# A change to a kernel

A Trainium2 kernel in raw Bass. Each change is traced through the code before it is run; then its result is given, and at the end why.

## The inputs

From the reference program:

~~~python
kernel_name = 'mk_seq_preln_d2_jaxref_r8_2072d0'
~~~

The reference program's inputs, by name, type and shape:

~~~text
L0_attn_X: float32 [1, 2048, 128]
L0_attn_W_in: float32 [128, 4096]
L0_attn_b_in: float32 [4096]
L0_attn_W_out: float32 [1024, 128]
L0_attn_b_out: float32 [128]
L0_ffn_w_gate: float32 [352, 128]
L0_ffn_w_up: float32 [352, 128]
L0_ffn_w_down: float32 [128, 352]
L1_attn_wq: float32 [1024, 128]
L1_attn_bq: float32 [1024]
L1_attn_wk: float32 [1024, 128]
L1_attn_bk: float32 [1024]
L1_attn_wv: float32 [1024, 128]
L1_attn_bv: float32 [1024]
L1_attn_wo: float32 [128, 1024]
L1_attn_bo: float32 [128]
L1_ffn_w_freq_real: float32 [128, 128]
L1_ffn_w_freq_imag: float32 [128, 128]
L1_ffn_bias: float32 [128]
~~~

## The kernel

This version passes the check below. Parts that the changes do not touch are left out, as marked.

~~~python
import numpy as np
import concourse.bass as bass
from concourse import mybir
from collections import deque
from contextlib import ExitStack
F32 = mybir.dt.float32
F32R = mybir.dt.float32r
BF16 = mybir.dt.bfloat16
ALU = mybir.AluOpType
ACT = mybir.ActivationFunctionType
AX = mybir.AxisListType
P = 128
T = 2048
E = 128
HEADS = 16
DH = 64
TILES = T // P
QB = 512
BLOCKS = T // QB
# ... lines 20 to 35 left out
def layer_norm(nc, ctx, x, xnT, identity, name):
    xn = ctx.enter_context(nc.sbuf_tensor(f"{name}_xn", [P, TILES, E], F32))
    stats = ctx.enter_context(nc.sbuf_tensor(f"{name}_stats", [P, TILES, 6], F32))
    moments = ctx.enter_context(nc.sbuf_tensor(f"{name}_moments", [P, TILES, 2], F32))
    std = ctx.enter_context(nc.sbuf_tensor(f"{name}_std", [P, TILES], F32))
    rstd = ctx.enter_context(nc.sbuf_tensor(f"{name}_rstd", [P, TILES], F32))
    eps = ctx.enter_context(nc.sbuf_tensor(f"{name}_eps", [P, 1], F32))
    if xnT is not None:
# ... lines 44 to 51 left out
    with nc.Block() as block:
        @block.vector
        def _(dve):
            dve.memset(eps[:, :], LN_EPS)
            for t in range(TILES):
                dve.bn_stats(stats[:, t, :], x[:, t, :]).then_inc(have_stats, 1)
            for t in range(TILES):
# ... lines 59 to 63 left out
            for t in range(TILES):
# ... lines 65 to 67 left out
        def _(act):
            act.wait_ge(have_moments, TILES)
            act.activation(std[:, :], moments[:, :, 1], ACT.Sqrt, bias=eps[:, 0:1]).then_inc(have_std, 1)
            if xnT is not None:
                for b in range(BLOCKS):
                    act.wait_ge(have_flipped, 4 * b + 4)
                    act.activation(xnT[:, b * QB:(b + 1) * QB], flipped[:, b % 2, :], ACT.Copy).then_inc(copied, 1)
        if xnT is not None:
            @block.tensor
            def _(pe):
                for t in range(TILES):
# ... lines 79 to 82 left out
                    pe.transpose(flipped[:, b % 2, (t % 4) * P:(t % 4 + 1) * P], xn[:, t, :],
                                 identity[:, :]).then_inc(have_flipped, 1)
    return xn
def distance_attention(nc, ctx, x, xnT, pairs_in, pairs_out, table_in, k_store):
    def sb(name, shape, dt=F32):
        return ctx.enter_context(nc.sbuf_tensor(f"da_{name}", shape, dt))
    def ps(name, shape):
        return ctx.enter_context(nc.psum_tensor(f"da_{name}", shape, F32))
    def sem(name):
        return ctx.enter_context(nc.semaphore(f"da_{name}"))
    EPS = 1e-4
    STEPS = PAIRS * BLOCKS
    UNITS = TILES
    TOTAL = STEPS * UNITS
# ... lines 97 to 104 left out
    k_both = sb("k_both", [P, 2, 2, T], F32R)
    q_high = sb("q_high", [P, 2, 2, QB], F32R)
    q_low = sb("q_low", [P, 2, 2, QB], F32R)
    values = sb("values", [P, 2, TILES, P])
# ... lines 109 to 116 left out
    ones = sb("ones", [P, DH])
# ... lines 118 to 124 left out
    zeroed = sem("zeroed")
    primed = sem("primed")
# ... lines 127 to 158 left out
    def pieces_of(s):
        p, j = divmod(s, BLOCKS)
        found = {}
        if s >= 2:
            found[4], found[11], found[13] = ("D", s - 2), ("G", s - 2), ("O", s - 2)
# ... lines 164 to 169 left out
    for piece in ahead():
# ... lines 171 to 178 left out
    def _(sp):
        def load_w(p):
            sp.dma_start(head_w[:, p % 2, :], pairs_in[p]).then_inc(loaded_w[p % 2], 16)
        def load_o(p):
            sp.dma_start(head_o[:, p % 2, :], pairs_out[p]).then_inc(loaded_o[p % 2], 16)
# ... lines 184 to 186 left out
        def store_k_top(p, b):
            cols = slice(b * QB, (b + 1) * QB)
            sp.wait_ge(k_rounded, p * BLOCKS + b + 1)
            for half in range(2):
                rows = slice(half * DH, (half + 1) * DH)
                for kind in range(2):
                    sp.dma_start(k_store[p % 2, rows, half, kind, cols],
                                 top[rows, :].bitcast(F32)).then_inc(k_stored[b], 16)
        def store_k_rest(p, b):
            cols = slice(b * QB, (b + 1) * QB)
            wait_used(("K", p, b))
            for half in range(2):
                other = slice((1 - half) * DH, (2 - half) * DH)
                sp.dma_start(k_store[p % 2, other, half, 0, cols],
                             rest[half * DH:(half + 1) * DH, :].bitcast(F32)).then_inc(k_stored[b], 16)
        def store_k_aux(p, b):
            cols = slice(b * QB, (b + 1) * QB)
            wait_used(("NK", p, b))
            for half in range(2):
                rows = slice((1 - half) * DH, (1 - half) * DH + AUX)
                sp.dma_start(k_store[p % 2, rows, half, 1, cols],
                             aux[rows, :].bitcast(F32)).then_inc(k_stored[b], 16)
        def load_k(p, b):
            cols = slice(b * QB, (b + 1) * QB)
# ... lines 211 to 213 left out
            sp.dma_start(k_both[:, :, 0, cols].bitcast(F32), k_store[p % 2, :, :, 0, cols]).then_inc(k_loaded[b], 16)
            sp.dma_start(k_both[0:DH + AUX, 0, 1, cols].bitcast(F32),
                         k_store[p % 2, 0:DH + AUX, 0, 1, cols]).then_inc(k_loaded[b], 16)
            sp.dma_start(k_both[0:AUX, 1, 1, cols].bitcast(F32),
                         k_store[p % 2, 0:AUX, 1, 1, cols]).then_inc(k_loaded[b], 16)
            sp.dma_start(k_both[DH:P, 1, 1, cols].bitcast(F32),
                         k_store[p % 2, DH:P, 1, 1, cols]).then_inc(k_loaded[b], 16)
        def move_q_top(s):
            sp.wait_ge(q_rounded, s + 1)
            for half in range(2):
                for to in range(2):
                    sp.dma_start(q_high[to * DH:(to + 1) * DH, s % 2, half, :].bitcast(F32),
                                 top[half * DH:(half + 1) * DH, :].bitcast(F32)).then_inc(q_loaded[s % 2], 16)
        def move_q_rest(s):
            wait_used(("Q", s))
            for half in range(2):
                rows = slice(half * DH, (half + 1) * DH)
                sp.dma_start(q_low[rows, s % 2, half, :].bitcast(F32),
                             rest[rows, :].bitcast(F32)).then_inc(q_loaded[s % 2], 16)
        def move_q_aux(s):
            wait_used(("NQ", s))
            for half in range(2):
                rows = slice((1 - half) * DH, (1 - half) * DH + AUX)
                sp.dma_start(q_low[rows, s % 2, half, :].bitcast(F32),
# ... lines 238 to 242 left out
        sp.wait_ge(primed, 1)
# ... lines 244 to 251 left out
        for s in range(STEPS):
            p, j = divmod(s, BLOCKS)
            more = p + 1 < PAIRS
            if j == 2 and 1 <= p < PAIRS - 1:
                wait_used(("O", (p - 1) * BLOCKS + 3))
# ... lines 257 to 278 left out
    def _(pe):
# ... lines 280 to 284 left out
        def project(piece, weight, b):
            out, full = claim(piece)
            pe.matmul(out, weight, xnT[:, b * QB:(b + 1) * QB], start=True, stop=True).then_inc(full, 1)
        def project_v(piece, p, b):
            out, full = claim(piece)
            for i in range(4):
                t = 4 * b + i
                last = pe.matmul(out[:, i * P:(i + 1) * P], xnT[:, t * P:(t + 1) * P],
# ... lines 293 to 297 left out
        def total(piece, t):
            out, full = claim(piece)
            pe.wait_ge(summed, (t + 1) * UNITS)
            for half in range(2):
                last = pe.matmul(out[half * DH:(half + 1) * DH, :], ones[:, :],
# ... lines 303 to 312 left out
        def run_piece(piece):
# ... lines 314 to 332 left out
            elif kind == "D":
# ... lines 334 to 340 left out
        def distances(s, c):
# ... lines 342 to 349 left out
            keys = slice(c * P, (c + 1) * P)
            for half in range(2):
                out = scores[:, g % 2, half * QB:(half + 1) * QB]
                pe.matmul(out, k_both[:, half, 0, keys], q_high[:, s % 2, half, :], start=True, stop=False)
                last = pe.matmul(out, k_both[:, half, 1, keys], q_low[:, s % 2, half, :], start=False, stop=True)
            last.then_inc(scored, 1)
        def mix(u):
# ... lines 357 to 365 left out
            for half in range(2):
                rows = slice(half * DH, (half + 1) * DH)
# ... lines 368 to 371 left out
        pe.wait_ge(primed, 1)
        pe.wait_ge(loaded_t, 16)
        for piece in ahead():
            run_piece(piece)
        for s in range(STEPS + 2):
            for c in range(UNITS):
                g = s * UNITS + c
                if g < TOTAL:
                    distances(s, c)
                if 0 <= g - LAG < TOTAL:
# ... lines 382 to 385 left out
    def _(act):
        act.wait_ge(primed, 1)
        spans = 0
        for b in range(TOTAL // BATCH):
# ... lines 390 to 406 left out
    def _(pool):
        pool.memset(k_both[DH:P, 0, 1, :].bitcast(F32), 0.0)
        pool.memset(q_low[DH:P, :, 0, :].bitcast(F32), 0.0).then_inc(zeroed, 1)
        pool.wait_ge(zeroed, 1)
        pool.memset(k_both[0:DH, 1, 1, :].bitcast(F32), 0.0)
        pool.memset(q_low[0:DH, :, 1, :].bitcast(F32), 0.0).then_inc(zeroed, 1)
        pool.wait_ge(zeroed, 2)
        pool.memset(ones[:, :], 1.0)
        pool.memset(eps[:, :], EPS).then_inc(primed, 1)
        for u in range(TOTAL):
# ... lines 417 to 420 left out
            if c == 1:
                if t >= 2:
                    bank, n = bank_of(("D", t - 2))
                    pool.wait_ge(side_full[bank], n + 1)
                pool.tensor_tensor(total, weights[:, (u - 1) % RING, :], weights[:, u % RING, :],
                                   ALU.add).then_inc(summed, 2)
            elif c >= 2:
                pool.wait_ge(summed, u)
                pool.tensor_tensor(total, total, weights[:, u % RING, :], ALU.add).then_inc(summed, 1)
    @block.vector
    def _(dve):
# ... lines 432 to 437 left out
        def keys_high(p, b):
            out, _ = wait_full(("K", p, b))
# ... lines 440 to 446 left out
            dve.tensor_scalar(full[:, :], out, bias(p, OFF_BK), None, ALU.add).then_inc(k_copied, 1)
            dve.tensor_scalar(top[:, :], out, bias(p, OFF_BK), None, ALU.add).then_inc(k_rounded, 1)
        def keys_rest(p, b):
            out, free = wait_full(("K", p, b))
            dve.wait_ge(k_copied, p * BLOCKS + b + 1)
            dve.scalar_tensor_tensor(square[:, :], out, bias(p, OFF_BK), full[:, :], ALU.add,
                                     ALU.mult).then_inc(k_squared, 1)
            dve.wait_ge(k_rounded, p * BLOCKS + b + 1)
            dve.scalar_tensor_tensor(rest[:, :], out, bias(p, OFF_BK), top[:, :].bitcast(F32), ALU.add,
                                     ALU.subtract).then_inc(free, 1)
        def queries_high(s):
            out, _ = wait_full(("Q", s))
# ... lines 459 to 465 left out
            dve.tensor_scalar(full[:, :], out, bias(s // BLOCKS, OFF_BQ), None, ALU.add).then_inc(q_copied, 1)
            dve.tensor_scalar(top[:, :], out, bias(s // BLOCKS, OFF_BQ), None, ALU.add).then_inc(q_rounded, 1)
        def queries_rest(s):
            out, free = wait_full(("Q", s))
            dve.wait_ge(q_copied, s + 1)
            dve.scalar_tensor_tensor(square[:, :], out, bias(s // BLOCKS, OFF_BQ), full[:, :], ALU.add,
                                     ALU.mult).then_inc(q_squared, 1)
            dve.wait_ge(q_rounded, s + 1)
            dve.scalar_tensor_tensor(rest[:, :], out, bias(s // BLOCKS, OFF_BQ), top[:, :].bitcast(F32), ALU.add,
                                     ALU.subtract).then_inc(free, 1)
        rounds = 0
        def rank_four(piece, add, keep):
# ... lines 478 to 480 left out
            dve.tensor_scalar(square[:, :].bitcast(F32R), out, add, None, ALU.add).then_inc(aux_rounded, 1)
            dve.wait_ge(aux_rounded, rounds)
            dve.scalar_tensor_tensor(aux[:, :], square[:, :], keep, out, ALU.mult,
                                     ALU.add).then_inc(free, 1)
        def value(p, b):
# ... lines 486 to 488 left out
            row = head_w[:, p % 2, OFF_BV:OFF_BV + P].unsqueeze(1).broadcast_to([P, 4, P])
            dve.tensor_tensor(values[:, p % 2, 4 * b:4 * b + 4, :], out.rearrange("p (t d) -> p t d", t=4), row,
                              ALU.add).then_inc(free, 1)
# ... lines 492 to 498 left out
        def denominator(t):
            out, free = wait_full(("D", t))
            if t:
                o_bank, o_n = bank_of(("O", t - 1))
                dve.wait_ge(side_free[o_bank], o_n + 1)
            dve.tensor_scalar(scaled[:, :], out, EPS, None, ALU.add).then_inc(free, 1)
        def invert(t, i):
            if i == 0:
                bank, n = bank_of(("D", t))
                dve.wait_ge(side_free[bank], n + 1)
            cols = slice(i * P, (i + 1) * P)
            dve.reciprocal(scaled[:, cols], scaled[:, cols]).then_inc(rden_done, 1)
        def apply_gate(t):
# ... lines 512 to 516 left out
            dve.scalar_tensor_tensor(scaled[:, :], out, head_o[:, t // BLOCKS % 2, E + P:E + P + 1], scaled[:, :],
                                     ALU.add, ALU.mult).then_inc(free, 1)
        def add_out(t):
            j = t % BLOCKS
            out, free = wait_full(("O", t))
            rows = x[:, 4 * j:4 * j + 4, :]
            dve.tensor_tensor(rows, rows, out.rearrange("p (t e) -> p t e", t=4), ALU.add).then_inc(free, 1)
        dve.wait_ge(primed, 1)
# ... lines 525 to 564 left out
def fp4_feed_forward(nc, ctx, x, xn, gate_in, up_in, down_in, identity):
    def sb(name, shape, dt=F32):
        return ctx.enter_context(nc.sbuf_tensor(f"ff_{name}", shape, dt))
    def ps(name, shape):
        return ctx.enter_context(nc.psum_tensor(f"ff_{name}", shape, F32))
    def sem(name):
        return ctx.enter_context(nc.semaphore(f"ff_{name}"))
    PAIRS = TILES // 2
# ... lines 573 to 583 left out
    x_q = sb("x_q", [P, TILES, E])
# ... lines 585 to 599 left out
    loaded = sem("loaded")
# ... lines 601 to 619 left out
    for c in range(BLOCKS):
        jobs.append((P, 4 * E, flat(xn[:, 4 * c:4 * c + 4, :]), flat(x_q[:, 4 * c:4 * c + 4, :])))
    FIRST_HIDDEN = len(jobs)
    for i in range(PAIRS):
        jobs.append((P, widest, flat(hidden[:, i % 2, :, :]), flat(hidden_q[:, i % 2, :, :])))
    def source_ready(engine, n):
        if n < FIRST_HIDDEN:
            engine.wait_ge(loaded, 48)
# ... lines 628 to 631 left out
    def spread(t, parts, slot, width):
        n = width // FP4_BLOCK
        return t[0:parts, slot, 0:n].unsqueeze(2).broadcast_to([parts, n, FP4_BLOCK])
    @block.sync
    def _(sp):
        sp.dma_start(gate_w[:, :, :], gate_in.rearrange("(c p) e -> p c e", p=CHUNK)).then_inc(loaded, 16)
        sp.dma_start(up_w[:, :, :], up_in.rearrange("(c p) e -> p c e", p=CHUNK)).then_inc(loaded, 16)
        sp.dma_start(down_w[:, :], down_in).then_inc(loaded, 16)
    @block.vector
    def _(dve):
# ... lines 642 to 647 left out
        def levels(n):
            parts, width, source, _ = jobs[n]
# ... lines 650 to 666 left out
            then(dve.scalar_tensor_tensor(out, over, FP4_MIDDLES[5], out, ALU.is_gt, ALU.add))
            then(dve.scalar_tensor_tensor(out, over, FP4_MIDDLES[4], out, ALU.is_gt, ALU.add))
            then(dve.tensor_scalar(out, out, 2.0, None, ALU.mult))
            for middle in FP4_MIDDLES[3:0:-1]:
                then(dve.scalar_tensor_tensor(out, over, middle, out, ALU.is_gt, ALU.add))
            dve.scalar_tensor_tensor(out, over, FP4_MIDDLES[0], out, ALU.is_gt, ALU.add).then_inc(levelled, 1)
        for n in range(FIRST_HIDDEN):
            levels(n)
        for i in range(PAIRS + 1):
# ... lines 676 to 683 left out
            if i >= 1:
                dve.wait_ge(down_ready, i)
                rows = x[:, 2 * (i - 1):2 * i, :]
                dve.tensor_tensor(rows, rows, downed[:, :, 0:E], ALU.add).then_inc(added, 1)
    @block.gpsimd
    def _(pool):
        for n, (parts, width, _, result) in enumerate(jobs):
# ... lines 691 to 701 left out
    def _(act):
        def magnitudes(n):
            parts, width, source, _ = jobs[n]
# ... lines 705 to 718 left out
        for n, (out, parts, width) in enumerate(((gate_t[:, :], P, INNER), (up_t[:, :], P, INNER),
# ... lines 720 to 722 left out
            act.activation(out, turned[0:parts, n % 2, 0:width], ACT.Copy).then_inc(turned_free, 1)
        magnitudes(6)
        for c in range(BLOCKS):
            act.wait_ge(turned_full, 3 + c + 1)
            act.activation(x_t[:, c * QB:(c + 1) * QB], turned[:, (3 + c) % 2, :], ACT.Copy).then_inc(turned_free, 1)
        swish(0)
        magnitudes(FIRST_HIDDEN)
        for i in range(PAIRS):
# ... lines 731 to 736 left out
            act.activation(hidden_t[:, i % 2, :, :], turned[0:CHUNK, :, :], ACT.Copy).then_inc(turned_free, 1)
    @block.tensor
    def _(pe):
        def turn(n, sources, out, parts):
            if n >= 2:
                pe.wait_ge(turned_free, n - 1)
            for i, source in enumerate(sources):
                last = pe.transpose(out(i), source, identity[0:parts, 0:parts])
# ... lines 745 to 756 left out
        for i in range(PAIRS + 1):
# ... lines 758 to 770 left out
            if i >= 1:
# ... lines 772 to 774 left out
                for t in range(2):
                    for c in range(CHUNKS):
                        last = pe.transpose(turned[0:CHUNK, t, c * P:(c + 1) * P],
                                            hidden_q[:, j % 2, t, c * CHUNK:(c + 1) * CHUNK], identity[:, :])
                last.then_inc(turned_full, 1)
                pe.wait_ge(turned_free, TURNS_BEFORE + j + 1)
                if j >= 1:
                    pe.wait_ge(added, j)
                for t in range(2):
                    for c in range(CHUNKS):
# ... lines 785 to 791 stand in the diff
        return ctx.enter_context(nc.psum_tensor(f"ca_{name}", shape, F32))
    def sem(name):
        return ctx.enter_context(nc.semaphore(f"ca_{name}"))
    RING = 8
    BANKS = 2
    SLOTS = 4
    LAG = 2
    FINDS = 2
    SIDES = 3
    SCALE = float(DH) ** -0.5
    STEPS = PAIRS * BLOCKS
# ... lines 803 to 805 left out
    rotary = sb("rotary", [P, 2, T])
    masks = sb("masks", [P, 2 * P], BF16)
    identity_b = sb("identity_b", [P, P], BF16)
    k_both = sb("k_both", [P, 2, 2, 2, T], F32R)
    q_high = sb("q_high", [P, SLOTS, 2, QB], F32R)
    q_low = sb("q_low", [P, SLOTS, 2, QB], F32R)
    values = sb("values", [P, 2, TILES, P])
    weights = sb("weights", [P, RING, 2, QB])
    sums = sb("sums", [P, 2, 2, QB])
    part = sb("part", [P, QB])
    top = sb("top", [P, QB], F32R)
    rest = sb("rest", [P, QB], F32R)
    aux = sb("aux", [8, P], F32R)
    outputs = sb("outputs", [P, 2, QB])
    maxima = sb("maxima", [P, 2, 2, 4, BLOCKS])
    highest = sb("highest", [P, 2, 2, 4])
    ones = sb("ones", [P, DH])
    zeros = sb("zeros", [P, 1])
    scores = ps("scores", [P, BANKS, QB])
# ... lines 825 to 834 stand in the diff
    weighed = sem("weighed")
    mixing = sem("mixing")
    summed = sem("summed")
    copied = sem("copied")
    side_full = [sem(f"side_full{i}") for i in range(SIDES)]
    side_free = [sem(f"side_free{i}") for i in range(SIDES)]
    found_full = sem("found_full")
    found_free = sem("found_free")
# ... lines 843 to 853 left out
    TOTAL = first[STEPS]
    step_of = [t for t in range(STEPS) for _ in range(first[t], first[t + 1])]
    spans = [0.1 + 0.5 * min(4, first[t + 1] - g) for t in range(STEPS) for g in range(first[t], first[t + 1])]
    starts = [sum(spans[:g]) for g in range(TOTAL + 1)]
# ... lines 858 to 862 left out
    PE_COST = {"KA": 1.0, "KB": 1.0, "QA": 1.0, "QB": 1.0, "V": 1.2, "M": 0.4, "X": 0.27, "D": 1.0, "O": 1.2}
    DVE_COST = {"KA": 0.8, "KB": 1.5, "QA": 0.8, "QB": 1.5, "V": 0.8, "M": 0.0, "X": 0.7, "D": 0.0, "O": 0.8}
    HELD = {"KB": 4.5, "QB": 4.5, "M": 0.8, "D": 4.5}
# ... lines 866 to 869 left out
    def merge(one, other):
        total = [max(1e-9, sum(weight(piece) for piece in stream)) for stream in (one, other)]
        done, at, merged = [0.0, 0.0], [0, 0], []
        while at[0] < len(one) or at[1] < len(other):
            which = 0 if at[1] == len(other) or at[0] < len(one) and done[0] * total[1] <= done[1] * total[0] else 1
            piece = (one, other)[which][at[which]]
            merged.append(piece)
# ... lines 877 to 879 left out
    def prepared():
# ... lines 881 to 884 left out
        due, latest = [], starts[TOTAL]
        for piece in reversed(pieces):
            latest = min(latest - weight(piece) / RATE, starts[max(0, first[piece[1]] - LAG)] - AHEAD.get(piece[0], 17.0))
            due.append(latest)
        return list(zip(pieces, reversed(due)))
    def arranged():
        rotations, searches, program = deque(), deque(), []
        for piece, due in prepared():
            (rotations if piece[0] in HEAVY else searches).append((piece, due))
        now, vector, finds, banks = 0.0, 0.0, deque([0.0] * FINDS), deque([0.0] * SIDES)
        moved = {}
        def put(piece):
            nonlocal now, vector
            kind = piece[0]
            now = max(now, (finds if kind == "X" else banks).popleft())
            now += PE_COST[kind]
            if DVE_COST[kind]:
                vector = max(vector, now + 0.2) + DVE_COST[kind]
            until = max(vector if DVE_COST[kind] else now, now) + HELD.get(kind, 0.2)
            (finds if kind == "X" else banks).append(until)
            if kind == "QB":
                moved[piece[1]] = until + 3.0
            program.append(("P", piece))
        def prepare(t):
            while rotations and rotations[0][0][1] <= t:
                put(rotations.popleft()[0])
            while searches and searches[0][0][1] <= t:
                put(searches.popleft()[0])
        prepare(0)
        program += [("S", g) for g in range(LAG)]
        later = deque()
        for g in range(TOTAL + 8):
            for atom in ("A", "S"):
                h = g if atom == "A" else g + LAG
                if h < TOTAL:
                    if atom == "S" and where(h)[3] == 0:
                        prepare(step_of[h])
# ... lines 922 to 931 stand in the diff
                        put(rotations.popleft()[0])
                for _ in range(2):
                    if not searches or searches[0][1] > main:
                        break
                    piece = searches[0][0]
                    if moved.get(piece[1], 1e9) > now or (finds if piece[0] == "X" else banks)[0] > now:
                        break
# ... lines 939 to 946 stand in the diff
        t = step_of[g]
        u = g - first[t]
        p, j = divmod(t, BLOCKS)
        return t, p, j, u, max(0, u - 4 * j) * P
    def needed(atom, what, piece):
        if atom == "A":
            return False
        if atom == "S":
            return where(what)[3] == 0 and piece[1] <= step_of[what] and piece[0] in ("KB", "QB", "M")
        if next_in_bank(piece) == what or what[0] == "O" and piece == ("D", what[1]):
# ... lines 957 to 962 left out
    for atom, piece in program:
# ... lines 964 to 974 left out
    def _(sp):
        def load_w(p):
            sp.dma_start(head_w[:, p % 2, :], pairs_in[p]).then_inc(loaded_w[p % 2], 16)
        def load_o(p):
            sp.dma_start(head_o[:, p % 2, :], pairs_out[p]).then_inc(loaded_o[p % 2], 16)
# ... lines 980 to 982 left out
        def half(h):
            return slice(h * DH, (h + 1) * DH)
        def move_keys(t):
            p, j = divmod(t, BLOCKS)
            cols = slice(j * QB, (j + 1) * QB)
            sp.wait_ge(rounded, 2 * t + 1)
            for h in range(2):
                for kind in range(2):
                    sp.dma_start(k_both[half(h), p % 2, h, kind, cols].bitcast(F32),
                                 top[half(h), :].bitcast(F32)).then_inc(top_moved[0], 16)
            wait_used(("KB", t))
            for h in range(2):
                sp.dma_start(k_both[half(1 - h), p % 2, h, 0, cols].bitcast(F32),
                             rest[half(h), :].bitcast(F32)).then_inc(rest_moved[0], 16)
        def move_queries(t):
            sp.wait_ge(rounded, 2 * t + 2)
            for h in range(2):
                for to in range(2):
                    sp.dma_start(q_high[half(to), t % SLOTS, h, :].bitcast(F32),
                                 top[half(h), :].bitcast(F32)).then_inc(top_moved[1], 16)
            wait_used(("QB", t))
            for h in range(2):
                sp.dma_start(q_low[half(h), t % SLOTS, h, :].bitcast(F32),
                             rest[half(h), :].bitcast(F32)).then_inc(rest_moved[1], 16)
        def move_maxima(t):
            wait_used(("M", t))
            for h in range(2):
# ... lines 1010 to 1022 stand in the diff
            kind, t = piece[0:2]
            if kind == "KB":
                move_keys(t)
            elif kind == "QB":
                move_queries(t)
            elif kind == "V" and t % BLOCKS == BLOCKS - 1 and t // BLOCKS + 2 < PAIRS:
                wait_used(("V", t))
                wait_used(("QB", t))
# ... lines 1031 to 1033 left out
            elif kind == "O" and t % BLOCKS == BLOCKS - 1 and t // BLOCKS + 2 < PAIRS:
                wait_used(("O", t))
                load_o(t // BLOCKS + 2)
    @block.tensor
    def _(pe):
# ... lines 1039 to 1046 left out
        def project(piece, col):
            p, j = divmod(piece[1], BLOCKS)
            out, full = claim(piece)
            pe.matmul(out, head_w[:, p % 2, col:col + P], xnT[:, j * QB:(j + 1) * QB],
                      start=True, stop=True).then_inc(full, 1)
        def project_v(piece):
            p, j = divmod(piece[1], BLOCKS)
            out, full = claim(piece)
            for i in range(4):
                c = 4 * j + i
                last = pe.matmul(out[:, i * P:(i + 1) * P], xnT[:, c * P:(c + 1) * P],
                                 head_w[:, p % 2, CA_V:CA_V + P], start=True, stop=True)
            last.then_inc(full, 1)
        def find_maxima(piece):
            t, m = piece[1:]
# ... lines 1062 to 1067 stand in the diff
                    pe.wait_ge(top_moved[kind], 16 * TOP_MOVES * (t + 1))
            if n >= FINDS:
                pe.wait_ge(found_free, n - FINDS + 1)
            diagonal = at + many == 4 * j + i + 1
            out = found[:, n % FINDS, :]
            last = pe.matmul(out[:, 0:many * P], q_high[:, t % SLOTS, h, i * P:(i + 1) * P],
                             k_both[:, p % 2, h, 0, at * P:(at + many) * P], start=True, stop=not diagonal)
            if diagonal:
                last = pe.matmul(out[:, (many - 1) * P:many * P], identity_b[:, :], masks[:, P:2 * P],
                                 start=False, stop=True)
            last.then_inc(found_full, 1)
        def spread_maxima(piece):
            t = piece[1]
            pe.wait_ge(top_done, t + 1)
            out, full = claim(piece)
            pe.matmul(out[0:8, 0:P], highest[:, t % 2, :, :].rearrange("p h i -> p (h i)"), minus_identity[:, :],
                      start=True, stop=True).then_inc(full, 1)
# ... lines 1085 to 1090 stand in the diff
                                 start=True, stop=True)
            last.then_inc(full, 1)
        def project_out(piece):
            t = piece[1]
            wait_used(("D", t))
            if t % BLOCKS == 0:
                pe.wait_ge(loaded_o[t // BLOCKS % 2], 16 * (t // BLOCKS // 2 + 1))
            out, full = claim(piece)
            for i in range(4):
                last = pe.matmul(out[:, i * P:(i + 1) * P], outputs[:, t % 2, i * P:(i + 1) * P],
                                 head_o[:, t // BLOCKS % 2, :], start=True, stop=True)
            last.then_inc(full, 1)
        def run_piece(piece):
# ... lines 1104 to 1118 left out
            elif kind == "M":
                spread_maxima(piece)
            elif kind == "D":
                total(piece)
            else:
                project_out(piece)
        def score(g):
            t, p, j, u, c0 = where(g)
            if u == 0:
# ... lines 1128 to 1133 stand in the diff
                if k >= BANKS:
                    pe.wait_ge(weighed, k - BANKS + 1)
                out = scores[:, k % BANKS, :]
                pe.matmul(out[:, c0:QB], k_both[:, p % 2, h, 0, keys], q_high[:, t % SLOTS, h, c0:QB],
                          start=True, stop=False)
                last = pe.matmul(out[:, c0:QB], k_both[:, p % 2, h, 1, keys], q_low[:, t % SLOTS, h, c0:QB],
                                 start=False, stop=u < 4 * j)
                if u >= 4 * j:
                    last = pe.matmul(out[:, c0:c0 + P], identity_b[:, :], masks[:, 0:P], start=False, stop=True)
                last.then_inc(score_full, 1)
        def mix(g):
            t, p, j, u, c0 = where(g)
            pe.wait_ge(weighed, 2 * g + 2)
            if u == 0 and t:
                pe.wait_ge(copied, t)
            if u == 4 * j:
                wait_used(("V", t))
            for h in range(2):
                rows = slice(h * DH, (h + 1) * DH)
# ... lines 1153 to 1161 stand in the diff
            elif atom == "S":
                score(what)
            else:
                run_piece(what)
    @block.scalar
    def _(act):
        def wait_side(piece):
            bank, n = bank_of(piece)
            act.wait_ge(side_full[bank], n + 1)
# ... lines 1171 to 1181 left out
        def round_keys(t):
# ... lines 1183 to 1188 left out
            act.activation(top[:, :], side[:, bank, :], ACT.Copy).then_inc(rounded, 1)
        def round_queries(t):
# ... lines 1191 to 1195 left out
            act.activation(top[:, :], side[:, bank, :], ACT.Copy).then_inc(rounded, 1)
        def round_maxima(t):
# ... lines 1198 to 1200 left out
            act.activation(aux[:, :], out[0:8, 0:P], ACT.Copy).then_inc(free, 1)
        def copy_mixed(t):
            act.wait_ge(mixing, first[t + 1])
            if t >= 2:
                bank, n = bank_of(("O", t - 2))
                act.wait_ge(side_full[bank], n + 1)
            act.activation(outputs[:, t % 2, :], mixed[:, :], ACT.Copy).then_inc(copied, 1)
        def invert(t):
            out, _ = wait_side(("D", t))
            act.activation(out, out, ACT.Ln).then_inc(logged, 1)
            act.wait_ge(logged, t + 1)
            act.activation(out, out, ACT.Exp, scale=-1.0).then_inc(inverted, 1)
        def run_piece(piece):
            kind, t = piece[0:2]
            if kind == "KB":
                round_keys(t)
            elif kind == "QB":
                round_queries(t)
            elif kind == "M":
                round_maxima(t)
# ... lines 1221 to 1230 stand in the diff
                run_piece(open_pieces.popleft()[1])
            if atom == "A":
                if what + 1 == first[step_of[what] + 1]:
                    copy_mixed(step_of[what])
            elif atom == "S":
                weigh(what)
                scored += 1
                while open_pieces and open_pieces[0][0] < scored - 1:
                    run_piece(open_pieces.popleft()[1])
            else:
                open_pieces.append((scored, what))
        for _, piece in open_pieces:
# ... lines 1243 to 1263 stand in the diff
            if u == 0 and t >= 2:
                bank, n = bank_of(("D", t - 2))
                pool.wait_ge(side_full[bank], n + 1)
            if u == 0 and j:
                continue
            pool.wait_ge(weighed, 2 * g + 2)
            if u == 0:
                pool.tensor_tensor(total, new, zeros[:, :].unsqueeze(1).broadcast_to([P, 2, QB]),
                                   ALU.add).then_inc(summed, 1)
            elif u == 1 and j:
                pool.tensor_tensor(total, weights[:, (g - 1) % RING, :, :], new, ALU.add).then_inc(summed, 2)
            else:
                pool.wait_ge(summed, g)
                pool.tensor_tensor(total, total, new, ALU.add).then_inc(summed, 1)
    @block.vector
    def _(dve):
        def bias(t, at):
            return head_w[:, t // BLOCKS % 2, at:at + 1]
        def wait_side(piece):
            bank, n = bank_of(piece)
            dve.wait_ge(side_full[bank], n + 1)
            return side[:, bank, :], side_free[bank]
        def columns(t, kind):
            j = t % BLOCKS
            return rotary[:, kind, j * QB:(j + 1) * QB]
# ... lines 1289 to 1294 stand in the diff
            out, _ = wait_side(piece)
            dve.scalar_tensor_tensor(out, out, bias(t, at), columns(t, 1), ALU.add, ALU.mult).then_inc(swung, 1)
            dve.wait_ge(swung, n)
            bank, k = bank_of(cosine)
            dve.wait_ge(side_free[bank], k + 1)
            dve.tensor_tensor(out, out, part[:, :], ALU.add).then_inc(joined, 1)
            dve.wait_ge(joined, n)
        def low_part(piece, n):
            bank = bank_of(piece)[0]
# ... lines 1304 to 1306 left out
        def value(piece):
# ... lines 1308 to 1310 left out
            row = head_w[:, p % 2, CA_BV:CA_BV + P].unsqueeze(1).broadcast_to([P, 4, P])
            dve.tensor_tensor(values[:, p % 2, 4 * j:4 * j + 4, :], out.rearrange("p (t d) -> p t d", t=4), row,
                              ALU.add).then_inc(free, 1)
# ... lines 1314 to 1322 left out
                dve.tensor_reduce(highest[:, t % 2, :, :], maxima[:, t % 2, :, :, 0:t % BLOCKS + 1], AX.X,
                                  ALU.max).then_inc(top_done, 1)
                dve.wait_ge(top_done, t + 1)
        def scale_mixed(t):
            bank = bank_of(("D", t))[0]
            dve.wait_ge(inverted, t + 1)
            dve.wait_ge(copied, t + 1)
            dve.tensor_tensor(outputs[:, t % 2, :], side[:, bank, :], outputs[:, t % 2, :],
                              ALU.mult).then_inc(side_free[bank], 1)
# ... lines 1332 to 1337 stand in the diff
            kind, t = piece[0:2]
            if kind == "KA":
                times_cosine(piece, CA_B)
            elif kind == "KB":
                add_sine(piece, ("KA", t), CA_B + 1, 2 * t + 1)
            elif kind == "QA":
                times_cosine(piece, CA_B + 2)
            elif kind == "QB":
                add_sine(piece, ("QA", t), CA_B + 3, 2 * t + 2)
# ... lines 1347 to 1350 left out
            elif kind == "O":
                add_out(t)
        def end(piece):
            kind, t = piece[0:2]
            if kind == "KB":
                if t:
                    dve.wait_ge(rest_moved[1], 16 * REST_MOVES * t)
                low_part(piece, 2 * t + 1)
            elif kind == "QB":
                dve.wait_ge(rest_moved[0], 16 * REST_MOVES * (t + 1))
# ... lines 1361 to 1368 stand in the diff
                end(open_pieces.popleft()[1])
            if atom == "S":
                scored += 1
                while open_pieces and open_pieces[0][0] < scored - 2:
                    end(open_pieces.popleft()[1])
            elif atom == "P":
                begin(what)
                open_pieces.append((scored, what))
        for _, piece in open_pieces:
            end(piece)
def fourier_feed_forward(nc, ctx, x, xnT, dft_in, freq_in, bias_row, out):
    def sb(name, shape, dt=F32):
        return ctx.enter_context(nc.sbuf_tensor(f"fo_{name}", shape, dt))
    def sem(name):
        return ctx.enter_context(nc.semaphore(f"fo_{name}"))
# ... lines 1384 to 1387 left out
    result = sb("result", [P, TILES, E])
    made = ctx.enter_context(nc.psum_tensor("fo_made", [P, QB], F32))
    product = ctx.enter_context(nc.psum_tensor("fo_product", [P, 2, QB], F32))
    loaded, first, split, second, mixer_done = (sem(n) for n in ("loaded", "first", "split", "second", "mixer_done"))
# ... lines 1392 to 1394 left out
    def _(sp):
        sp.dma_start(dft[:, :, :], dft_in).then_inc(loaded, 16)
        sp.dma_start(freq[:, :, :], freq_in).then_inc(loaded, 16)
# ... lines 1398 to 1403 left out
    def _(pe):
        pe.wait_ge(loaded, 32)
# ... lines 1406 to 1413 left out
        for b in range(BLOCKS):
            if b >= 2:
                pe.wait_ge(added, b - 1)
            for i in range(4):
                t = 4 * b + i
                last = pe.matmul(product[:, b % 2, i * P:(i + 1) * P], xnT[:, t * P:(t + 1) * P],
# ... lines 1420 to 1422 left out
    def _(act):
        act.wait_ge(first, 1)
        act.activation(parts[:, :, :], made[:, 0:2 * E], ACT.Copy).then_inc(split, 1)
        act.wait_ge(second, 1)
        act.activation(mixer[:, :], made[:, 2 * E:3 * E], ACT.Copy, scale=1.0 / E).then_inc(mixer_done, 1)
    @block.vector
    def _(dve):
        for b in range(BLOCKS):
            tiles = slice(4 * b, 4 * b + 4)
            row = bias_row.unsqueeze(1).broadcast_to([P, 4, E])
            dve.tensor_tensor(result[:, tiles, :], x[:, tiles, :], row, ALU.add).then_inc(biased, 1)
        for b in range(BLOCKS):
            tiles = slice(4 * b, 4 * b + 4)
            dve.wait_ge(multiplied, b + 1)
            dve.wait_ge(biased, b + 1)
            dve.tensor_tensor(result[:, tiles, :], result[:, tiles, :],
                              product[:, b % 2, :].rearrange("p (t e) -> p t e", t=4), ALU.add).then_inc(added, 1)
def run(nc, x_in, pairs_in, pairs_out, pair_table_in, identity_in, rows_in, gate_in, up_in, down_in,
        causal_in, causal_out, rotary_in, masks_in, minus_in, dft_in, freq_in, out):
    with ExitStack() as ctx:
        x = ctx.enter_context(nc.sbuf_tensor("x", [P, TILES, E], F32))
        xnT = ctx.enter_context(nc.sbuf_tensor("xnT", [P, T], F32))
        k_store = nc.dram_tensor("k_store", (2, P, 2, 2, T), F32).ap()
        minus_identity = ctx.enter_context(nc.sbuf_tensor("minus_identity", [P, P], F32))
        identity = ctx.enter_context(nc.sbuf_tensor("identity", [P, P], F32))
        bias_rows = ctx.enter_context(nc.sbuf_tensor("bias_rows", [P, 3, E], F32))
        loaded = ctx.enter_context(nc.semaphore("loaded"))
        stored = ctx.enter_context(nc.semaphore("stored"))
        biased = ctx.enter_context(nc.semaphore("biased"))
        with nc.Block() as block:
            @block.sync
            def _(sp):
                sp.dma_start(x[:, :, :], x_in.rearrange("(t p) e -> p t e", p=P)).then_inc(loaded, 16)
                sp.dma_start(identity[:, :], identity_in).then_inc(loaded, 16)
                sp.dma_start(bias_rows[:, :, :], rows_in).then_inc(loaded, 16)
                sp.dma_start(minus_identity[:, :], minus_in).then_inc(loaded, 16)
                sp.wait_ge(loaded, 64)
        with ExitStack() as stage:
            layer_norm(nc, stage, x, xnT, identity, "ln0")
        def add_row(n):
            with nc.Block() as block:
                @block.vector
                def _(dve):
                    row = bias_rows[:, n, :].unsqueeze(1).broadcast_to([P, TILES, E])
                    dve.tensor_tensor(x[:, :, :], x[:, :, :], row, ALU.add)
        add_row(0)
        with ExitStack() as stage:
            distance_attention(nc, stage, x, xnT, pairs_in, pairs_out, pair_table_in, k_store)
        with ExitStack() as stage:
            xn = layer_norm(nc, stage, x, None, identity, "ln1")
# ... lines 1473 to 1481 stand in the diff
            fourier_feed_forward(nc, stage, x, xnT, dft_in, freq_in, bias_rows[:, 2, :], out)
def kernel(**inputs):
    from concourse import bacc
    from concourse.bass_utils import run_bass_kernel_spmd
    a = {k: np.asarray(v) for k, v in inputs.items()}
    w = a["L0_attn_W_in"].reshape(E, PAIRS, 2, 4, DH).transpose(1, 3, 0, 2, 4).reshape(PAIRS, 4, E, P)
    b = a["L0_attn_b_in"].reshape(PAIRS, 2, 4, DH).transpose(0, 2, 1, 3).reshape(PAIRS, 4, P)
    v_rows = np.broadcast_to(b[:, 2][:, None, :], (PAIRS, E, P))
    pairs = np.concatenate([w[:, 1], w[:, 0], w[:, 2], b[:, 1][:, :, None], b[:, 0][:, :, None], v_rows], axis=2)
    wo = a["L0_attn_W_out"].reshape(PAIRS, P, E)
    pairs_out = np.concatenate([wo, w[:, 3], b[:, 3][:, :, None]], axis=2)
    pair_table = np.zeros((P, PAIR_TABLE), np.float32)
    for half in range(2):
        rows, base = slice(half * DH, (half + 1) * DH), (1 - half) * DH
# ... lines 1496 to 1506 left out
    bv = np.broadcast_to(a["L1_attn_bv"].reshape(PAIRS, 1, P), (PAIRS, E, P))
    causal = np.concatenate([wk, wk[:, :, swap], wq, wq[:, :, swap], wv, bk, bk[:, swap], bq, bq[:, swap], bv], axis=2)
    co = a["L1_attn_wo"].T.reshape(PAIRS, P, E)
    theta = np.float32(10000.0) ** (np.arange(0, DH, 2, dtype=np.float32) / np.float32(DH))
# ... lines 1511 to 1513 left out
    rotary = np.stack([np.cos(turns), np.sin(turns) * sign], axis=1).astype(np.float32)
    p = np.arange(P)[:, None]
    column = np.arange(P)[None, :]
    masks = np.concatenate([np.where(column < p, -1e30, 0.0), np.where(column > p, -1e30, 0.0)],
# ... lines 1518 to 1520 left out
    rows = np.stack([np.broadcast_to(a[n], (P, E)) for n in ("L0_attn_b_out", "L1_attn_bo", "L1_ffn_bias")], axis=1)
    arrays = {
        "x": a["L0_attn_X"].reshape(T, E),
        "pairs_in": pairs,
        "pairs_out": pairs_out,
        "pair_table": pair_table,
        "identity": np.eye(P, dtype=np.float32),
# ... lines 1528 to 1532 left out
        "causal_out": co,
        "rotary": rotary,
        "masks": masks,
# ... lines 1536 to 1546 left out
~~~

## The check

Each version is built for the chip and then run in the instruction-level simulator with its race detector on. The run must end, and the outputs must be finite and agree with the reference within bounds. A version can fail by a data race, a semaphore race, a deadlock, NaN or inf, wrong values, a read of memory that it has not written, or a refusal by the build. The simulator fills memory that was never written with NaN and refuses most reads of bytes that still belong to an earlier tile. The race detector takes semaphore waits and drains, with what follows from them, as order. Queue order serves between TensorE's matmuls and transposes, except in the row-tile case below; on another engine it does not order a compute instruction's write after an earlier compute instruction's read, whatever the distance. It also counts as data races, when nothing orders them, two engines on one PSUM bank and 32-partition quadrant, reads included; two matmuls from different row tiles of one tiling mode into one bank and quadrant; and two Pool instructions in which different Q7 cores both read or both write the same 16 partitions, the cores being counted from each operand's start partition. A wait on an engine's compute instruction covers its earlier compute instructions. Most reads of SBUF or PSUM bytes last written under another tensor's name are refused, padding included.

## Change 1, to the kernel above

~~~diff
--- before.py
+++ after.py
@@ -785,7 +785,7 @@
                         last = pe.matmul(downed[:, t, 0:E], hidden_t[:, j % 2, t, c * P:(c + 1) * P],
                                          down_t[:, c, :], start=c == 0, stop=c == CHUNKS - 1)
                 last.then_inc(down_ready, 1)
-def causal_attention(nc, ctx, x, xnT, pairs_in, pairs_out, rotary_in, masks_in, minus_identity, identity):
+def causal_attention(nc, ctx, x, xnT, pairs_in, pairs_out, rotary_in, masks_in, minus_identity, identity, out_row):
     def sb(name, shape, dt=F32):
         return ctx.enter_context(nc.sbuf_tensor(f"ca_{name}", shape, dt))
     def ps(name, shape):
@@ -825,10 +825,13 @@
     mixed = ps("mixed", [P, QB])
     found = ps("found", [P, FINDS, QB])
     side = ps("side", [P, SIDES, QB])
-    loaded = sem("loaded")
+    loaded_masks = sem("loaded_masks")
+    loaded_r = [sem(f"loaded_r{b}") for b in range(BLOCKS)]
+    row_added = sem("row_added")
     loaded_w = [sem("loaded_w0"), sem("loaded_w1")]
     loaded_o = [sem("loaded_o0"), sem("loaded_o1")]
-    zeroed = sem("zeroed")
+    k_filled = sem("k_filled")
+    q_filled = sem("q_filled")
     primed = sem("primed")
     cast = sem("cast")
     score_full = sem("score_full")
@@ -922,10 +925,13 @@
                     program.append((atom, h))
                     now += 0.1 + (spans[h] - 0.1) / 2
                     if atom == "A" and h + 1 == first[step_of[h] + 1]:
-                        later += [(g + 4, ("D", step_of[h])), (g + 6, ("O", step_of[h]))]
+                        later.append((g + 4, ("D", step_of[h])))
                 main = starts[min(g, TOTAL)]
                 if later and later[0][0] <= g and banks[0] <= now:
-                    put(later.popleft()[1])
+                    piece = later.popleft()[1]
+                    put(piece)
+                    if piece[0] == "D":
+                        later.append((g + 4, ("O", piece[1])))
                 elif rotations and rotations[0][1] <= main and banks[0] <= now:
                     piece = rotations[0][0]
                     if piece[0][0] != "Q" or piece[1] < SLOTS or g >= first[piece[1] - SLOTS + 1] - LAG:
@@ -939,8 +945,11 @@
                     if piece[0] == "M" and finds[-1] + 0.4 > now:
                         break
                     put(searches.popleft()[0])
-        for _, piece in later:
+        while later:
+            piece = later.popleft()[1]
             put(piece)
+            if piece[0] == "D":
+                later.append((TOTAL, ("O", piece[1])))
         assert not rotations and not searches
         return program
     def where(g):
@@ -1010,13 +1019,18 @@
                 row = slice((1 - h) * DH, (1 - h) * DH + 1)
                 sp.dma_start(q_low[row, t % SLOTS, h, :].rearrange("p (i q) -> p i q", i=4).bitcast(F32),
                              aux[4 * h:4 * h + 4, :].bitcast(F32)).then_inc(aux_moved[t % 2], 16)
+        def load_rotary(b):
+            cols = slice(b * QB, (b + 1) * QB)
+            sp.dma_start(rotary[:, :, cols], rotary_in[:, :, cols]).then_inc(loaded_r[b], 16)
         load_w(0)
-        sp.dma_start(rotary[:, :, :], rotary_in).then_inc(loaded, 16)
-        sp.dma_start(part[:, 0:2 * P], masks_in).then_inc(loaded, 16)
+        load_rotary(0)
+        sp.dma_start(outputs[:, 1, 0:2 * P], masks_in).then_inc(loaded_masks, 16)
+        for b in range(1, BLOCKS):
+            load_rotary(b)
         load_w(1)
         load_o(0)
         load_o(1)
-        sp.wait_ge(primed, 1)
+        sp.wait_ge(q_filled, 2)
         for atom, piece in program:
             if atom != "P":
                 continue
@@ -1062,6 +1076,8 @@
             h, i, at, many = groups(t)[m]
             p, j = divmod(t, BLOCKS)
             n = found_at[piece]
+            if t == 0 and m == 0:
+                pe.wait_ge(cast, 2)
             if m == 0:
                 pe.wait_ge(rest_moved[0], 16 * REST_MOVES * (t + 1))
                 for kind in range(2):
@@ -1085,6 +1101,8 @@
         def total(piece):
             t = piece[1]
             pe.wait_ge(summed, first[t + 1])
+            if t == 0:
+                pe.wait_ge(primed, 1)
             out, full = claim(piece)
             for h in range(2):
                 last = pe.matmul(out[h * DH:(h + 1) * DH, :], ones[:, :], sums[:, t % 2, h, :],
@@ -1128,6 +1146,10 @@
                 pe.wait_ge(aux_moved[t % 2], 16 * AUX_MOVES * (t // 2 + 1))
                 for kind in range(2):
                     pe.wait_ge(rest_moved[kind], 16 * REST_MOVES * (t + 1))
+                if t < SLOTS:
+                    pe.wait_ge(q_filled, 2)
+                if j == 0 and p < 2:
+                    pe.wait_ge(k_filled, 2 * p + 2)
             keys = slice(u * P, (u + 1) * P)
             for h in range(2):
                 k = 2 * g + h
@@ -1153,9 +1175,6 @@
                 last = pe.matmul(mixed[rows, c0:QB], values[:, p % 2, u, rows], weights[:, g % RING, h, c0:QB],
                                  start=u == 0, stop=u == 4 * j + 3)
             last.then_inc(mixing, 1)
-        pe.wait_ge(primed, 1)
-        pe.wait_ge(cast, 2)
-        pe.wait_ge(loaded, 32)
         for atom, what in program:
             if atom == "A":
                 mix(what)
@@ -1221,10 +1240,9 @@
             elif kind == "D":
                 invert(t)
         act.preload_act_table_set(LOG_EXP_SET)
-        act.wait_ge(loaded, 32)
-        act.activation(masks[:, :], part[:, 0:2 * P], ACT.Copy).then_inc(cast, 1)
         act.activation(identity_b[:, :], identity[:, :], ACT.Copy).then_inc(cast, 1)
-        act.wait_ge(primed, 1)
+        act.wait_ge(loaded_masks, 16)
+        act.activation(masks[:, :], outputs[:, 1, 0:2 * P], ACT.Copy).then_inc(cast, 1)
         open_pieces, scored = deque(), 0
         for atom, what in program:
             while any(needed(atom, what, piece) for _, piece in open_pieces):
@@ -1243,21 +1261,21 @@
             run_piece(piece)
     @block.gpsimd
     def _(pool):
-        pool.memset(k_both[DH:P, :, 0, 1, :].bitcast(F32), 0.0).then_inc(zeroed, 1)
-        pool.wait_ge(zeroed, 1)
-        pool.memset(k_both[0:DH, :, 1, 1, :].bitcast(F32), 0.0).then_inc(zeroed, 1)
-        pool.wait_ge(zeroed, 2)
-        pool.memset(k_both[DH:DH + 1, :, 0, 1, :].bitcast(F32), 1.0).then_inc(zeroed, 1)
-        pool.wait_ge(zeroed, 3)
-        pool.memset(k_both[0:1, :, 1, 1, :].bitcast(F32), 1.0).then_inc(zeroed, 1)
-        pool.wait_ge(zeroed, 4)
-        pool.memset(q_low[DH:P, :, 0, :].bitcast(F32), 0.0).then_inc(zeroed, 1)
-        pool.wait_ge(zeroed, 5)
-        pool.memset(q_low[0:DH, :, 1, :].bitcast(F32), 0.0).then_inc(zeroed, 1)
-        pool.wait_ge(zeroed, 6)
+        pool.memset(q_low[DH:P, :, 0, :].bitcast(F32), 0.0).then_inc(q_filled, 1)
+        pool.memset(q_low[0:DH, :, 1, :].bitcast(F32), 0.0).then_inc(q_filled, 1)
+        pool.wait_ge(q_filled, 2)
+        for p in range(2):
+            if p:
+                pool.wait_ge(k_filled, 2)
+            pool.memset(k_both[DH:P, p, 0, 1, :].bitcast(F32), 1.0).then_inc(k_filled, 1)
+            pool.memset(k_both[0:DH, p, 1, 1, :].bitcast(F32), 1.0).then_inc(k_filled, 1)
+        pool.wait_ge(k_filled, 4)
         pool.memset(zeros[:, :], 0.0)
         pool.memset(ones[:, :], 1.0).then_inc(primed, 1)
         pool.wait_ge(primed, 1)
+        pool.tensor_tensor(x[:, :, :], x[:, :, :], out_row.unsqueeze(1).broadcast_to([P, TILES, E]),
+                           ALU.add).then_inc(row_added, 1)
+        pool.wait_ge(row_added, 1)
         for g in range(TOTAL):
             t, p, j, u, c0 = where(g)
             total, new = sums[:, t % 2, :, c0:QB], weights[:, g % RING, :, c0:QB]
@@ -1289,6 +1307,7 @@
         def times_cosine(piece, at):
             t = piece[1]
             out, free = wait_side(piece)
+            dve.wait_ge(loaded_r[t % BLOCKS], 16)
             dve.scalar_tensor_tensor(part[:, :], out, bias(t, at), columns(t, 0), ALU.add, ALU.mult).then_inc(free, 1)
         def add_sine(piece, cosine, at, n):
             t = piece[1]
@@ -1332,6 +1351,8 @@
         def add_out(t):
             j = t % BLOCKS
             out, free = wait_side(("O", t))
+            if t == 0:
+                dve.wait_ge(row_added, 1)
             rows = x[:, 4 * j:4 * j + 4, :]
             dve.tensor_tensor(rows, rows, out.rearrange("p (t e) -> p t e", t=4), ALU.add).then_inc(free, 1)
         def begin(piece):
@@ -1361,8 +1382,6 @@
                 low_part(piece, 2 * t + 2)
             elif kind == "D":
                 scale_mixed(t)
-        dve.wait_ge(loaded, 32)
-        dve.wait_ge(cast, 2)
         open_pieces, scored = deque(), 0
         for atom, what in program:
             while any(needed(atom, what, piece) for _, piece in open_pieces):
@@ -1473,9 +1492,9 @@
             fp4_feed_forward(nc, stage, x, xn, gate_in, up_in, down_in, identity)
         with ExitStack() as stage:
             layer_norm(nc, stage, x, xnT, identity, "ln2")
-        add_row(1)
         with ExitStack() as stage:
-            causal_attention(nc, stage, x, xnT, causal_in, causal_out, rotary_in, masks_in, minus_identity, identity)
+            causal_attention(nc, stage, x, xnT, causal_in, causal_out, rotary_in, masks_in, minus_identity, identity,
+                             bias_rows[:, 1, :])
         with ExitStack() as stage:
             layer_norm(nc, stage, x, xnT, identity, "ln3")
         with ExitStack() as stage:
~~~

### Trace

1. The diff, in order.
- `causal_attention` gains `out_row`.
- Semaphores: `loaded` becomes `loaded_masks`, `loaded_r[0..3]`; `zeroed` becomes `k_filled`, `q_filled`; `row_added` is new.
- `arranged`: O(t) enters `later` only when D(t) is put, 4 trips later; the tail loop does likewise.
- SP: rotary arrives in four column blocks; masks land in `outputs[:, 1, 0:2P]` rather than `part`; SP waits `q_filled` 2 rather than `primed`.
- PE: opening waits go; `cast` 2 moves to the first X, `primed` to `total(0)`, `q_filled`/`k_filled` to `score`.
- ACT: casts reordered, `primed` wait dropped.
- Pool: q fills first, k fills are all 1.0, then x += row.
- DVE: `loaded_r` in `times_cosine`, `row_added` in `add_out(0)`, opening waits dropped. `add_row(1)` goes.

2. Values of the k fill. Formerly rows DH:P of `[p, 0, 1]` were 0 with row DH at 1; now all 64 rows are 1.0. The matmul pairs them with `q_low[DH:P, slot, 0, :]`, which is memset to 0.0 and then receives only one row, `(1 - h) * DH` = 64 for h=0, from `move_maxima`. Contributions: 63 rows of 1·0 and one of 1·aux. For h=1, rows 0:64 are 1 and q row 0 carries aux. The product is as before.

3. Do the fills overlap the key DMAs? For h=0, kind 1, the DMA writes rows 0:64 of `[p, 0, 1]`, the fill rows 64:128. For h=1, the DMA writes rows 64:128 and the fill 0:64. The rest moves go to kind 0. The q rest moves write `half(h)` and the fill the other half. Only the aux rows overlap, and SP stands behind `sp.wait_ge(q_filled, 2)`.

4. Pool core rule. The q fills start at 64 and 0: four cores each, partitions 64-127 and 0-63, disjoint. The next fill, at 64, follows `wait_ge(q_filled, 2)`. The p=0 fills are disjoint; p=1 waits `k_filled` 2; the full-width `zeros` memset waits 4. `zeros`, `ones` and x all use 128 partitions from 0, the same core map. `zeros` is covered by the `primed` wait.

5. Can a fill wait be met by the wrong increment? PE waits `k_filled` 2 at t=0; increments 3 and 4 are issued only after Pool's own wait for 2, so 2 means both p=0 fills. At t=4 (p=1, j=0) it waits 4, the total. `q_filled` ends at 2 and every wait is for 2. Every later score follows these waits on PE, so slots 0..3 and both k slots are covered.

6. What did PE's removed waits cover? `primed` covered k, q_low and `ones`: the first two are in step 5, and `ones` is read only in `total`, where t=0 waits `primed`. `cast` covered `masks` and `identity_b`: `find_maxima` reads them after the t=0, m=0 wait, and `prepare(0)` places all t=0 searches before ("S", 0), so `score` reads them later on the same queue. `loaded` covered nothing PE reads directly. D is put in t order, so D(0) is the first total.

7. Mask staging in `outputs` slot 1. The DMA writes 256 of 512 fp32 columns and ACT reads after `loaded_masks` 16. The next writer is `copy_mixed(1)`, also ACT, and queue order does not protect that write after the read. It waits `mixing` >= first[2] = 12; PE issued those mixes after its `cast` 2 wait, and 2 requires both casts. So mask read → cast → PE → mixing → ACT write is a chain of waits. `copy_mixed(0)` writes slot 0. `part` is no longer staged, so DVE's lost `cast` wait protects nothing.

8. Rotary. KA(t) waits `loaded_r[t % 4]` 16, one DMA per semaphore. Block 3: columns 1536:2048, read at t=3. KB/QB read kind 1 of the same columns after KA(t) on DVE; the DMA covers both kinds. t=4 meets the value already reached. The four destinations are disjoint.

9. ACT without `primed`. The printed ACT work (`round_*`, `copy_mixed`, `invert`) names neither `ones` nor `zeros`. `weigh` is left out; whether it takes `zeros` as bias cannot be seen. The max subtraction goes through the aux row of the matmul, so no per-partition bias is evident. No fault follows from the printed lines.

10. x += row on Pool. Both operands are SBUF fp32, no PSUM, and the broadcast has the form `add_row` used. In this function x is otherwise touched only by `add_out`; O(0) is its first call and waits `row_added` 1. ln2 sits in an earlier Block, and `xn`/`xnT` were formed before the row was added, as before. The sum remains (x + row) + out. `add_row(1)` is gone, so the row is not added twice. Pool waits for no other engine before it, so its lateness only holds up `row_added` and `summed`.

11. Order of D and O. Suppose step 3 ends at trip g. D(3) is due g+4. Step 4 (j=0, 4 units) ends at g+4 and its D(4) is appended, due g+8, before D(3) is put and O(3) appended, due g+8. The order becomes D3, D4, O3, O4. Does anything assume O3 before D4? `outputs` slots: D3 and O3 use slot 1, D4 slot 0. `logged`, `inverted` and `copied` count in t, and D remains monotone; O too, so `load_o` and `loaded_o` hold. `project_out` waits `wait_used(("D", t))`, and D precedes O by construction.

12. Deadlock question: `copy_mixed(5)` waits for O(3)'s full, and PE's first mix of step 6 waits `copied` 6, so O(3) must precede that mix on PE. Step 5 has 8 units and ends at g+12; O(3) can be put from g+9 and the mix is at g+13. `later` has priority over rotations and is held only by `banks[0] <= now`; the longest hold is 4.5 plus small terms, against roughly 2 per full unit, so two or three trips. That fits, though the exact model run cannot be completed since `weight`, `first` and the piece list are left out. For longer steps the gap is larger. `copy_mixed(4)` waits O(2): step 2 ended 16 trips before g, so it is long placed.

13. Tail: step 31's D is due TOTAL+3 and O at TOTAL+7, still within `range(TOTAL + 8)`; if delayed, the `while later` loop puts D and then O. None is lost.

14. DVE closing order: begin(O3) forces end(D3) through `what[0] == "O" and piece == ("D", what[1])`. D4 between them waits only `inverted` 5 and `copied` 5, whose producers do not need O3. ACT runs an open D piece at the latest before the O piece of the same step. No cycle appears.

15. Weighing: the riskiest new access is the mask staging in `outputs` slot 1, closed by `pe.wait_ge(cast, 2)` ahead of the mixes that `copy_mixed(1)` waits on. The moved O pieces carry a small deadlock risk and the unseen `weigh` a small race risk. The forecast is that the version passes.

Verdict before the run: it passes the check (chance of passing: 82 in 100).

### Result

The version passed the check. It also gave the right result on a Trainium2 chip.

## Why change 1 passed

A near version failed with a data race:

~~~text
RaceCondition: Serialization hazard (Pool instruction with Q7 core 0 writing SBUF partitions 64-79 then Pool instruction with Q7 core 4 writing SBUF partitions 64-79): the earlier instruction is Pool instruction #526 and engine Pool is only synchronized with Pool instructions through #521 when the current instruction issues; two Q7 cores both reading, or both writing, the same 16 SBUF partitions at the same time can corrupt data and hang the Pool engine (seen on trn2 hardware). Make the Pool engine wait for the earlier instruction's completion before it issues the current one.
Earlier instruction:
[cut]
~~~

From that version to this one:

~~~diff
--- before.py
+++ after.py
@@ -1264,12 +1264,17 @@
         pool.memset(q_low[DH:P, :, 0, :].bitcast(F32), 0.0).then_inc(q_filled, 1)
         pool.memset(q_low[0:DH, :, 1, :].bitcast(F32), 0.0).then_inc(q_filled, 1)
+        pool.wait_ge(q_filled, 2)
         for p in range(2):
+            if p:
+                pool.wait_ge(k_filled, 2)
             pool.memset(k_both[DH:P, p, 0, 1, :].bitcast(F32), 1.0).then_inc(k_filled, 1)
             pool.memset(k_both[0:DH, p, 1, 1, :].bitcast(F32), 1.0).then_inc(k_filled, 1)
+        pool.wait_ge(k_filled, 4)
         pool.memset(zeros[:, :], 0.0)
         pool.memset(ones[:, :], 1.0).then_inc(primed, 1)
+        pool.wait_ge(primed, 1)
         pool.tensor_tensor(x[:, :, :], x[:, :, :], out_row.unsqueeze(1).broadcast_to([P, TILES, E]),
                            ALU.add).then_inc(row_added, 1)
-        pool.wait_ge(primed, 1)
+        pool.wait_ge(row_added, 1)
         for g in range(TOTAL):
             t, p, j, u, c0 = where(g)
~~~

The place most easily broken is the Pool prologue, where fills starting at partition 64 are followed by full-width memsets. The deciding rule comes from the message: two Q7 cores must not both write the same 16 partitions unless Pool waits for the earlier instruction. Cores are counted from the operand's start.

A memset on `k_both[DH:P, p, 0, 1, :]` starts at 64, so core 0 writes 64-79. `pool.memset(zeros[:, :], 0.0)` starts at 0, so core 4 writes 64-79. `pool.wait_ge(k_filled, 4)` stands between them. All four k fills are then complete, and the q fills were already covered by `pool.wait_ge(q_filled, 2)`.

The near version had neither wait, and its first Pool wait came only after the x addition. Its message names core 0, then core 4, on 64-79, with #526 unfinished and Pool synchronized only through #521. The likely pair is a k fill starting at 64 and the `zeros` memset; the message as cut names neither buffer. The 64-row fills starting at 0 reach only partitions 0-63, so they cannot be the later instruction.

Before the change, a `zeroed` wait followed each fill, and the last, `pool.wait_ge(zeroed, 6)`, made sure that all six were complete before `zeros`. The new `k_filled` and `q_filled` waits take over that duty.

The trace in hindsight. The forecast was right. Step 4 decided it: it compared start partitions and closed the change of core map with "the full-width `zeros` memset waits 4", the same place where the near version failed. Recounts agree: first[2] is 4 + 8 = 12, step 3 has 16 units, and D(31) and O(31) fall due at TOTAL+3 and TOTAL+7. Step 9 rested on the left-out `weigh`, and step 12 on the left-out `weight` and piece list. The run settles both doubts for this build: no race was reported over `zeros`, and the D and O order did not deadlock.

To carry over. When Pool fills are reordered or their waits thinned, count Q7 cores from each operand's start partition, and check that a completion wait stands between a fill starting at 64 and a following full-width instruction.
